# A change to a kernel

A Trainium2 kernel in raw Bass. Each change is traced through the code before it is run; then its result is given, and at the end why.

## The inputs

From the reference program:

~~~python
kernel_name = 'mk_decoder_preln_d2_seqx_r8_9af73f'
~~~

The reference program's inputs, by name, type and shape:

~~~text
x: float32 [64, 64, 128]
ctx_768: float32 [64, 64, 96]
L0_attn_W_in: float32 [512, 128]
L0_attn_conv_w: float32 [256, 1, 4]
L0_attn_conv_b: float32 [256]
L0_attn_W_x: float32 [40, 256]
L0_attn_W_dt: float32 [256, 8]
L0_attn_b_dt: float32 [256]
L0_attn_A_log: float32 [256, 16]
L0_attn_D: float32 [256]
L0_attn_W_out: float32 [128, 256]
L0_xattn_Wq: float32 [128, 128]
L0_xattn_bq: float32 [128]
L0_xattn_Wk: float32 [96, 128]
L0_xattn_bk: float32 [128]
L0_xattn_Wv: float32 [96, 128]
L0_xattn_bv: float32 [128]
L0_xattn_Wo: float32 [128, 128]
L0_xattn_bo: float32 [128]
L0_ffn_Wg: float32 [128, 8]
L0_ffn_W1: float32 [8, 128, 512]
L0_ffn_b1: float32 [8, 512]
L0_ffn_W2: float32 [8, 512, 128]
L0_ffn_b2: float32 [8, 128]
L1_attn_in_proj_weight: float32 [384, 128]
L1_attn_in_proj_bias: float32 [384]
L1_attn_out_proj_weight: float32 [128, 128]
L1_attn_out_proj_bias: float32 [128]
L1_xattn_Wq: float32 [128, 128]
L1_xattn_bq: float32 [128]
L1_xattn_Wk: float32 [96, 128]
L1_xattn_bk: float32 [128]
L1_xattn_Wv: float32 [96, 128]
L1_xattn_bv: float32 [128]
L1_xattn_Wo: float32 [128, 128]
L1_xattn_bo: float32 [128]
L1_ffn_router_w: float32 [8, 128]
L1_ffn_gate_w: float32 [8, 128, 256]
L1_ffn_gate_b: float32 [8, 256]
L1_ffn_up_w: float32 [8, 128, 256]
L1_ffn_up_b: float32 [8, 256]
L1_ffn_down_w: float32 [8, 256, 128]
L1_ffn_down_b: float32 [8, 128]
~~~

## The kernel

This version passes the check below. Parts that the changes do not touch are left out, as marked.

~~~python
import numpy as np
from contextlib import ExitStack
import concourse.bass as bass
from concourse import mybir
BATCH, SEQ, D, DC = 64, 64, 128, 96
TOKENS = BATCH * SEQ
P = 128
GROUP = 512
TILES = GROUP // P
GROUPS = TOKENS // GROUP
EXPERTS = 8
HEADS, HD = 16, 8
LN_EPS = 1e-5
F32 = mybir.dt.float32
BF16 = mybir.dt.bfloat16
I32 = mybir.dt.int32
ALU = mybir.AluOpType
ACT = mybir.ActivationFunctionType
AX = mybir.AxisListType
class Count:
    def __init__(self, sem, base=0):
        self.sem, self.base, self.n = sem, base, 0
    def at(self, n):
        return self.base + n
    def __call__(self, ins):
        ins.then_inc(self.sem, 1)
        self.n += 1
        return ins
def linker(eng, count):
    def link(ins):
        count(ins)
        eng.wait_ge(count.sem, count.at(count.n))
        return ins
    return link
def bc(ap, axis, n):
    ap = ap.unsqueeze(axis)
    shape = list(ap.shape)
    shape[axis] = n
    return ap.broadcast_to(shape)
def rows(dram, g):
    return dram.rearrange("(n p) d -> p n d", p=P)[:, bass.ds(g * TILES, TILES), :]
class Memory:
    def __init__(self, nc, ctx, prefix):
        self.nc, self.ctx, self.prefix = nc, ctx, prefix
        self.sems = []
    def sb(self, name, shape, dt=F32):
        return self.ctx.enter_context(self.nc.sbuf_tensor(f"{self.prefix}_{name}", shape, dt))
    def ps(self, name, shape):
        return self.ctx.enter_context(self.nc.psum_tensor(f"{self.prefix}_{name}", shape, F32))
    def sem(self, name):
        self.sems.append(self.nc.alloc_semaphore(name=f"{self.prefix}_{name}"))
        return self.sems[-1]
    def clear(self):
        self.nc.clear_and_free_semaphores(self.sems)
        self.nc.all_engine_barrier()
class LayerNorm:
    LINKS = 3
# ... lines 58 to 77 left out
def layer_norm_apply(v, x, ln, xn):
    for t in range(TILES):
        ins = v.tensor_scalar(xn[:, t, :], x[:, t, :], ln.mean[:, t:t + 1], ln.rstd[:, t:t + 1],
                              ALU.subtract, ALU.mult)
    return ins
def reach(eng, sem, value):
    if not (isinstance(value, int) and value <= 0):
        eng.wait_ge(sem, value)
def everything(t):
    return t[tuple(slice(None) for _ in t.shape)]
def sequence_rows(dram, half, g, n):
    return dram.rearrange("(s t u) d -> u s t d", u=2, t=BATCH // 2)[half, :, bass.ds(g * TILES, n * TILES), :]
def attention_phase(nc, pre, w, src, dst, ctxT, self_attn=False, guarded=False):
    CLAMP = 10000.0
    C = D if self_attn else DC
    UNITS = 8
    SLOTS = 2 * UNITS
    STEPS = GROUPS // 2
    KEYS = SEQ
    LAG = 2
    SCALE = float(HD) ** -0.5
    HALF = P // 2
    with ExitStack() as ctx:
        m = Memory(nc, ctx, pre)
        ctx.callback(m.clear)
        wq = m.sb("wq", [D, P])
# ... lines 104 to 147 left out
        o_used, rden_done = m.sem("o_used"), m.sem("rden_done")
        ot_psum, ot_ready, y_psum, y_done = m.sem("ot_psum"), m.sem("ot_ready"), m.sem("y_psum"), m.sem("y_done")
        x_out, chain, guard, nan_added = m.sem("x_out"), m.sem("chain"), m.sem("guard"), m.sem("nan_added")
        flag_psum = m.sem("flag_psum")
        block = ctx.enter_context(nc.Block())
        NW = 12
# ... lines 154 to 163 left out
        def two_groups(eng, step):
            step(0, True, False)
            with eng.Fori(1, STEPS - 1) as i:
                step(i, False, False)
            step(STEPS - 1, False, True)
        def at_most(count):
            return min(count, GROUPS) if isinstance(count, int) else count
        def xg(g):
            return x[:, bass.ds(g * TILES, TILES), :]
        loads = [(ident, "ident"), (wq, pre + "_wq"), (wk, pre + "_wk"), (wv, pre + "_wv"), (wo, pre + "_wo"),
                 (bq, pre + "_bq"), (bk, pre + "_bk"), (mask, "mask"), (quarter, "quarter")]
        if guarded:
            loads += [(wv_all, pre + "_wv_all"), (bv_col, pre + "_bv_col")]
        @block.sync
        def _(sp):
            def load(g, n, sem):
                if self_attn:
                    for half in range(2):
                        sp.dma_start(x[half * HALF:(half + 1) * HALF, g * TILES:(g + n) * TILES, :],
                                     sequence_rows(src, half, g, n)).then_inc(sem, 16)
                else:
                    sp.dma_start(x[:, g * TILES:(g + n) * TILES, :],
                                 src.rearrange("(n p) d -> p n d", p=P)[:, g * TILES:(g + n) * TILES, :]
                                 ).then_inc(sem, 16)
            load(0, 1, x_first)
            if not self_attn:
                sp.dma_start(kv[:, :], ctxT).then_inc(kv_in, 16)
            for buf, name in loads[0::2]:
                sp.dma_start(everything(buf), w[name]).then_inc(w_in, 16)
            load(1, GROUPS - 1, x_rest)
            def store(g):
                sp.wait_ge(y_done, g + 1)
                if self_attn:
                    for half in range(2):
                        sp.dma_start(sequence_rows(dst, half, g, 1),
                                     x[half * HALF:(half + 1) * HALF, bass.ds(g * TILES, TILES), :]
                                     ).then_inc(x_out, 16)
                else:
                    sp.dma_start(rows(dst, g), xg(g)).then_inc(x_out, 16)
            sp.wait_ge(x_first, 16 * (2 if self_attn else 1))
            sp.wait_ge(x_rest, 16 * (2 if self_attn else 1))
            with sp.Fori(0, GROUPS) as g:
                store(g)
            sp.wait_ge(x_out, 16 * GROUPS * (2 if self_attn else 1))
        @block.gpsimd
        def _(pool):
            pool.memset(ln.minus_half[:, :], -0.5).then_inc(consts, 1)
            pool.memset(everything(v1), 1.0).then_inc(consts, 1)
            if guarded:
                pool.memset(ones[:, :], 1.0).then_inc(consts, 1)
                pool.memset(nan_sum[:, :], 0.0).then_inc(consts, 1)
            pool.wait_ge(consts, 4 if guarded else 2)
            def rstd(g):
                pool.wait_ge(var_ready, g + 1)
                pool.tensor_tensor(ln.rstd[:, :], ln.var_eps[:, :], ln.minus_half[:, :],
                                   ALU.pow).then_inc(rstd_ready, 1)
            def add_bias(g):
                pool.wait_ge(xn_ready, g + 1)
                pool.tensor_tensor(xg(g), xg(g), bc(bo[:, :], 1, TILES), ALU.add).then_inc(xb_ready, 1)
            def nan_sums(g, par):
                pool.wait_ge(q_ready, g + 1)
                pool.tensor_tensor(nan_sum[:, :], nan_sum[:, :], qT[:, par, 0, :], ALU.add).then_inc(nan_added, 1)
                pool.wait_ge(nan_added, 2 * g + 1)
                pool.wait_ge(k_ready, g + 1)
                pool.tensor_tensor(nan_sum[:, :], nan_sum[:, :], kT[:, par, 0, :], ALU.add).then_inc(nan_added, 1)
                pool.wait_ge(nan_added, 2 * g + 2)
            rstd(0)
            pool.wait_ge(w_in, 16 * NW)
            rstd(1)
            add_bias(0)
            if guarded:
                nan_sums(0, 0)
            def step(i, first, last):
                for s in range(SLOTS):
                    c, u = 2 * i + s // UNITS, s % UNITS
                    if guarded and u == 5 and not (last and s >= UNITS):
                        nan_sums(c + 1, 1 - s // UNITS)
                    if u == 5 and not last:
                        rstd(c + 2)
                    if u == 6 and not (last and s >= UNITS):
                        add_bias(c + 1)
            two_groups(pool, step)
        @block.vector
        def _(v):
# ... lines 248 to 254 left out
            def normal(g):
                reach(v, xT_psum, g)
                v.wait_ge(rstd_ready, g + 1)
                layer_norm_apply(v, xg(g), ln, xn).then_inc(xn_ready, 1)
                v.wait_ge(xn_ready, g + 1)
# ... lines 260 to 314 left out
            def residual(g):
                v.wait_ge(xb_ready, g + 1)
                v.wait_ge(y_psum, g + 1)
                v.tensor_tensor(xg(g), pM[:, 1, :].rearrange("p (t d) -> p t d", d=D), xg(g),
                                ALU.add).then_inc(y_done, 1)
            layer_norm(1, link)
            normal(1)
# ... lines 322 to 326 left out
            LINKS = ln.LINKS
# ... lines 328 to 351 left out
            else:
# ... lines 353 to 365 left out
                for g in range(GROUPS):
                    v.wait_ge(y_psum, g + 1)
                    v.wait_ge(xb_ready, g + 1)
                    v.tensor_tensor(xg(g), pM[:, g % 2, :].rearrange("p (t d) -> p t d", d=D), xg(g),
                                    ALU.add).then_inc(y_done, 1)
        @block.scalar
        def _(act):
            for buf, name in loads[1::2]:
                act.dma_start(everything(buf), w[name]).then_inc(w_in, 16)
            for half in range(2):
                act.dma_start(bv[half * HALF:(half + 1) * HALF, :],
                              w[pre + "_bv"][half].partition_broadcast(HALF)).then_inc(w_in, 16)
            act.dma_start(bo[:, :], w[pre + "_bo"].partition_broadcast(P)).then_inc(w_in, 16)
            act.wait_ge(w_in, 16 * NW)
            act.wait_ge(setup, 1)
# ... lines 381 to 386 left out
            def copy_kv(g):
                if not self_attn:
                    act.wait_ge(kv_in, 16)
                    reach(act, v_psum, g)
                    act.activation(kvg[:, :], kv[:, bass.ds(g * GROUP, GROUP)], ACT.Identity).then_inc(kvg_ready, 1)
            def copy_k(g, par):
                act.wait_ge(k_psum, g + 1)
# ... lines 394 to 409 left out
            def exponent(n, s):
                act.wait_ge(s_used, n + 1)
                act.activation(s_sb[:, s % 4, :], s_sb[:, s % 4, :], ACT.Exp).then_inc(exp_done, 1)
            def copy_pt(n, s):
                act.wait_ge(pt_psum, n + 1)
                reach(act, pv_psum, n - 1)
                act.activation(pt_sb[:, s % 2, :], pPT[:, :], ACT.Identity).then_inc(pt_ready, 1)
            def copy_po(n, s):
                act.wait_ge(pv_psum, n + 1)
                reach(act, o_psum, n - 1)
                act.activation(ot_sb[:, s % 2, :], pOT[:, :], ACT.Identity).then_inc(po_ready, 1)
            def copy_oT(g):
                act.wait_ge(ot_psum, g + 1)
                if guarded:
                    out = oT[:, bass.ds(g * GROUP, GROUP)]
                else:
                    reach(act, y_psum, g)
# ... lines 427 to 457 left out
            N = GROUPS * UNITS
# ... lines 459 to 465 left out
        def _(pe):
# ... lines 467 to 474 left out
            def project_k(g):
# ... lines 476 to 481 left out
                else:
                    reach(pe, y_done, g - 2)
                    reach(pe, v_ready, g)
                pe.matmul(pM[:, 1, :], wk[:, :], (xnT if self_attn else kvg)[:, :],
                          start=True, stop=True).then_inc(k_psum, 1)
            def project_q(g):
                pe.wait_ge(xnT_ready, g + 1)
                pe.matmul(pM[:, 0, :], wq[:, :], xnT[:, :], start=True, stop=True).then_inc(q_psum, 1)
# ... lines 490 to 542 left out
            def project_o(g):
                pe.wait_ge(ot_ready, g + 1)
                pe.wait_ge(v_ready, at_most(g + 3))
                if isinstance(g, int) and g == GROUPS - 1:
                    pe.wait_ge(y_done, g)
                for t in range(TILES):
                    ins = pe.matmul(pM[:, 1, t * P:(t + 1) * P], oT[:, t * P:(t + 1) * P], wo[:, :],
# ... lines 550 to 590 left out
            N = GROUPS * UNITS
# ... lines 592 to 603 left out
            else:
# ... lines 605 to 609 left out
                for g in range(GROUPS):
                    reach(pe, y_done, g - 1)
                    for t in range(TILES):
                        t0 = g * GROUP + t * P
# ... lines 614 to 616 left out
def mamba_phase(nc, pre, w, src, dst):
    N = 16
    RANK = 8
    TAPS = 4
    EXP_AND_LN = "natural_log_exp_and_others"
    PAD = TAPS - 1
    SEQS = GROUP // SEQ
    SLOTS = 2 * N
    STEPS = GROUPS // 2
    XD = 2 * N + RANK
    AHEAD = 3
    with ExitStack() as ctx:
        m = Memory(nc, ctx, pre)
        ctx.callback(m.clear)
        ident = m.sb("ident", [P, P])
# ... lines 632 to 684 left out
        NW = 11
        def two_groups(eng, step):
            step(0, True, False)
            with eng.Fori(1, STEPS - 1) as i:
                step(i, False, False)
            step(STEPS - 1, False, True)
        def at_most(count):
            return min(count, GROUPS) if isinstance(count, int) else count
        def xg(g):
            return x[:, bass.ds(g * TILES, TILES), :]
        @block.sync
        def _(sp):
            def load(g, n, sem):
                sp.dma_start(x[:, g * TILES:(g + n) * TILES, :],
                             src.rearrange("(n p) d -> p n d", p=P)[:, g * TILES:(g + n) * TILES, :]
                             ).then_inc(sem, 16)
            load(0, 1, x_first)
            for buf, name in ((ident, "ident"), (w_in_t, "w_in_t"), (conv_b, "conv_b"), (w_x, "w_x"),
                              (w_dt, "w_dt"), (b_dt, "b_dt"), (a_neg, "a_log"), (d_skip, "d_skip"),
                              (w_out_t, "w_out_t"), (sel, "sel")):
                sp.dma_start(everything(buf), w[name if name == "ident" else f"{pre}_{name}"]).then_inc(w_in, 16)
            sp.dma_start(conv_w[:, :, :, :], w[pre + "_conv_w"].partition_broadcast(P)).then_inc(w_in, 16)
            load(1, GROUPS - 1, x_rest)
            sp.wait_ge(x_first, 16)
            sp.wait_ge(x_rest, 16)
            with sp.Fori(0, GROUPS) as g:
                sp.wait_ge(o_done, g + 1)
                sp.dma_start(rows(dst, g), xg(g)).then_inc(x_out, 16)
            sp.wait_ge(x_out, 16 * GROUPS)
        @block.gpsimd
        def _(pool):
            pool.memset(ln.minus_half[:, :], -0.5).then_inc(consts, 1)
            pool.memset(dA[:, :, :, :, 0:1], 0.0).then_inc(consts, 1)
            pool.memset(xnT[:, :, 0:PAD], 0.0).then_inc(consts, 1)
            pool.wait_ge(consts, 3)
            def rstd(g):
                pool.wait_ge(var_ready, g + 1)
                pool.tensor_tensor(ln.rstd[:, :], ln.var_eps[:, :], ln.minus_half[:, :],
                                   ALU.pow).then_inc(rstd_ready, 1)
            def soft_fix(g):
                pool.wait_ge(ln_ready, g + 1)
                pool.wait_ge(err_ready, g + 1)
                pool.tensor_tensor(lnv[:, :, :], lnv[:, :, :], e1[:, :, :], ALU.subtract).then_inc(fix_ready, 1)
            def times_b(k, s):
                pool.wait_ge(b_ready, k + 1)
                reach(pool, scan_done, k - 3)
                pool.tensor_tensor(dbx[:, s % 4, :, :], u[:, s // N, :, :], bc(b_sb[:, s % 4, :], 1, 2),
                                   ALU.mult).then_inc(dbx_ready, 1)
            rstd(0)
            rstd(1)
            soft_fix(0)
            def step(i, first, last):
                for s in range(SLOTS):
                    c, n = 2 * i + s // N, s % N
                    if n == 0:
                        pool.wait_ge(u_ready, c + 1)
                    times_b(i * SLOTS + s, s)
                    if n == 14 and not last:
                        rstd(c + 2)
                    if n == 14 and not (last and s >= N):
                        soft_fix(c + 1)
            two_groups(pool, step)
# ... lines 747 to 750 left out
            def layer_norm(g, link):
                if isinstance(g, int) and g == 1:
                    v.wait_ge(x_rest, 16)
                layer_norm_stats(v, link, xg(g), ln)
                v.tensor_tensor(ln.var_eps[:, :], ln.m2[:, :], ln.dm2[:, :], ALU.add).then_inc(var_ready, 1)
            def normalised(g):
                reach(v, xT_psum, g)
                v.wait_ge(rstd_ready, g + 1)
                layer_norm_apply(v, xg(g), ln, xn).then_inc(xn_ready, 1)
                v.wait_ge(xn_ready, g + 1)
            def split_rest(g, par):
                v.wait_ge(hi_ready, g + 1)
                v.tensor_tensor(rest[32:64, :], pM[0:32, 0, :], split[0:32, par, :],
                                ALU.subtract).then_inc(rest_ready, 1)
            def split_last(g, par):
                v.wait_ge(mid_ready, g + 1)
                v.tensor_tensor(split[64:96, par, :], rest[32:64, :], split[32:64, par, :],
                                ALU.subtract).then_inc(split_ready, 1)
            def rounding_of_1p(g):
                v.wait_ge(soft_link, 2 * g + 2)
                v.scalar_tensor_tensor(e1[:, :, :], e1p[:, :, :], -1.0, e1[:, :, :], ALU.add,
                                       ALU.subtract).then_inc(err_ready, 1)
            def make_dt(g, par):
                reach(v, da_ready, (g - 1) * N)
                v.wait_ge(fix_ready, g + 1)
                v.wait_ge(relu_ready, g + 1)
                v.tensor_tensor(dt[:, par, :, :], lnv[:, :, :], relu[:, :, :], ALU.add).then_inc(dt_ready, 1)
            def make_u(g, par):
                v.wait_ge(dt_ready, g + 1)
                v.wait_ge(xs_ready, g + 1)
                reach(v, dbx_ready, (g - 1) * N)
                v.tensor_tensor(u[:, par, :, :], dt[:, par, :, :], xs[:, par, :, :], ALU.mult).then_inc(u_ready, 1)
# ... lines 783 to 803 left out
            def gate(g, par):
                v.wait_ge(y_used, g + 1)
                v.wait_ge(zg_ready, g + 1)
                reach(v, o_psum, g)
                v.tensor_tensor(y_gated[:, :, :], y_skip[:, :, :], z_gate[:, :, :], ALU.mult).then_inc(y_ready, 1)
            def residual(g):
                v.wait_ge(o_psum, g + 1)
                v.tensor_tensor(xg(g), pM[:, 1, :].rearrange("p (t d) -> p t d", d=D), xg(g),
                                ALU.add).then_inc(o_done, 1)
# ... lines 813 to 875 left out
            def copy_z(g, half):
                reach(act, zg_ready, g)
                act.wait_ge(z_psum, 2 * g + half + 1)
                act.activation(z[:, half, :], pM[:, 1 - half, :], ACT.Identity).then_inc(z_ready, 1)
            def silu_z(g):
                act.wait_ge(z_ready, 2 * g + 2)
                reach(act, y_ready, g)
                act.activation(z_gate[:, :, :], z[:, :, :], ACT.Silu).then_inc(zg_ready, 1)
# ... lines 884 to 895 left out
            def split_second(g, par):
                act.wait_ge(rest_ready, g + 1)
                act.activation(split[32:64, par, :], rest[32:64, :], ACT.Identity).then_inc(mid_ready, 1)
# ... lines 899 to 909 left out
            def logarithm(g):
                act.wait_ge(soft_link, 2 * g + 2)
                act.activation(lnv[:, :, :], e1p[:, :, :], ACT.Ln).then_inc(ln_ready, 1)
# ... lines 913 to 919 left out
            def copy_b(k, s):
                act.wait_ge(b_psum, k + 1)
                reach(act, dbx_ready, k - 3)
                act.activation(b_sb[:, s % 4, :], pB[:, s % 2, :], ACT.Identity).then_inc(b_ready, 1)
# ... lines 924 to 959 left out
        def _(pe):
# ... lines 961 to 967 left out
            def project_z(g, half):
                pe.wait_ge(relu_ready, g + 1)
                pe.matmul(pM[:, 1 - half, :].rearrange("p (b t) -> p b t", t=SEQ), w_in_t[:, 2 + half, :],
                          xnT[:, :, PAD:PAD + SEQ], start=True, stop=True).then_inc(z_psum, 1)
# ... lines 972 to 991 left out
            def send_b(k, s):
                reach(pe, b_ready, k - 1)
                pe.matmul(pB[:, s % 2, :], sel_bf[:, s % N, :], split[:, s // N, :], start=True,
                          stop=True).then_inc(b_psum, 1)
            def send_c(k, s):
                reach(pe, hc_ready, k - 1)
                pe.matmul(pC[:, s % 2, :], sel_bf[:, N + s % N, :], split[:, s // N, :], start=True,
                          stop=True).then_inc(c_psum, 1)
# ... lines 1000 to 1034 left out
                    if n == N - AHEAD and not (last and half == 1):
                        pe.wait_ge(split_ready, c + 2)
                    if not (last and s >= SLOTS - AHEAD):
                        send_b(k + AHEAD, (s + AHEAD) % SLOTS)
                    if not (first and s < 1):
                        send_c(k - 1, (s - 1) % SLOTS)
                    if not (first and s < 3):
                        add_state(k - 3, (s - 3) % SLOTS, c if n >= 3 else c - 1)
                    if not (last and half == 1):
                        if n == 0:
                            turn_x(c + 1)
                        if n in (2, 3):
                            project_x(c + 1, 0, (0, 1) if n == 2 else (2, 3))
                        if n in (4, 5):
                            project_x(c + 1, 1, (0, 1) if n == 4 else (2, 3))
                        if n == 7:
                            project_bcdt(c + 1, 1 - half)
                        if n == 10:
                            project_dt(c + 1)
                        if n == 13:
                            project_z(c + 1, 0)
                            project_z(c + 1, 1)
                    if n == 8 and not (first and half == 0):
                        project_out(c - 1)
            two_groups(pe, step)
            K = GROUPS * N
            send_c(K - 1, SLOTS - 1)
            for k in range(K - 3, K):
                add_state(k, k % SLOTS, GROUPS - 1)
            project_out(GROUPS - 1)
BLOCK = 256
SUBS = BLOCK // P
BLOCKS = 2 * TOKENS // BLOCK + EXPERTS - 1
CAP = TOKENS + BLOCK
ROW = D + 4
FAR = float(2 ** 20)
def sparse_ffn_phase(nc, pre, w, src, dst, gated):
    HC = 2 if gated else 4
    MM = 4
    E = EXPERTS
    W1, W2 = MM * P, HC * D
    WCAT = W1 + W2 + MM + D
    TPG = TILES * E
    XBUFS, WBUFS = 8, 5
    LANES = GROUPS * TILES
    slots = nc.dram_tensor(f"{pre}_slots", (E * CAP + BLOCK, ROW), F32).ap()
    answers = nc.dram_tensor(f"{pre}_answers", (2 * TOKENS, D), F32).ap()
    with ExitStack() as ctx:
        m = Memory(nc, ctx, pre)
        ctx.callback(m.clear)
        ident = m.sb("ident", [P, P])
        tri = m.sb("tri", [P, P])
        tri_bf = m.sb("tri_bf", [P, P], BF16)
        ones_bf = m.sb("ones_bf", [P, P], BF16)
        wr = m.sb("wr", [D, E])
        rev = m.sb("rev", [P, E])
        region = m.sb("region", [P, E])
        ids = m.sb("ids", [P, GROUPS, 2, TILES], I32)
        plan = m.sb("plan", [1, 16 + E * E + BLOCKS])
        x = m.sb("x", [P, GROUPS * TILES, D])
        stats = m.sb("stats", [P, LANES, 6])
        ln_sum, mean, diff, m2, dm2, var_eps, rstd, minus_half = (
            m.sb(k, [P, LANES]) for k in ("ln_sum", "mean", "diff", "m2", "dm2", "var_eps", "rstd", "minus_half"))
        line = m.sb("line", [P, GROUPS, 2, TILES, ROW])
        pad = m.sb("pad", [P, SUBS, ROW])
        xnT = m.sb("xnT", [D, 2, GROUP])
        lgs = m.sb("lgs", [P, GROUPS, TILES, E])
        max2 = m.sb("max2", [P, GROUPS, TILES])
        max1, kmax1, kmax2 = (m.sb(f"r1_{i}", [P, TILES]) for i in range(3))
        key1, l2, key2, full = (m.sb(f"r8_{i}", [P, TILES, E]) for i in range(4))
        oh = m.sb("oh", [P, 2, TILES, E])
        both = m.sb("both", [P, 2, TILES, E], BF16)
        tile_sum = m.sb("tile_sum", [P, E])
        carry = m.sb("carry", [P, GROUPS + 1, E])
        carry_bf = m.sb("carry_bf", [P, 2, E], BF16)
        at = m.sb("at", [P, 2, TILES, E])
        at_sum = m.sb("at_sum", [P, 2, TILES])
        pos = m.sb("pos", [P, GROUPS, 2, TILES], I32)
        count = m.sb("count", [1, E])
        tail = m.sb("tail", [1, E], I32)
        over = m.sb("over", [1, E, 16])
        nblk = m.sb("nblk", [1, E])
        upto = m.sb("upto", [1, E, E])
        incl = m.sb("incl", [1, E])
        past = m.sb("past", [1, BLOCKS, E])
        which = m.sb("which", [1, BLOCKS])
        before = m.sb("before", [1, BLOCKS])
        table = m.sb("table", [1, 2, BLOCKS], I32)
        weight = m.sb("weight", [P, GROUPS * TILES, 2])
        e2 = m.sb("e2", [P, GROUPS * TILES])
        ex = m.sb("ex", [P, GROUPS * TILES, E]) if gated else None
        zsum = m.sb("zsum", [P, GROUPS * TILES])
        wbuf = m.sb("wbuf", [P, WBUFS, WCAT])
        xblk = m.sb("xblk", [P, XBUFS, SUBS, ROW])
        xT = m.sb("xT", [D, 2, BLOCK])
        hT = m.sb("hT", [P, 2, HC, BLOCK])
        sg = m.sb("sg", [P, 2, HC, BLOCK]) if gated else None
        yblk = m.sb("yblk", [P, XBUFS, SUBS, D])
        ya = m.sb("ya", [P, GROUPS * TILES, 2, D])
        bank = m.ps("bank", [P, 8, GROUP])
        T0, L0, R0 = 0, 2, 4
        H0, Y0, X0 = 0, 4, 6
        consts_in, x_first, x_rest = m.sem("consts_in"), m.sem("x_first"), m.sem("x_rest")
        consts, bf_ready, ids_done = m.sem("consts"), m.sem("bf_ready"), m.sem("ids_done")
        var_ready, rstd_ready, xn_ready = m.sem("var_ready"), m.sem("rstd_ready"), m.sem("xn_ready")
        xT_psum, xnT_ready, twin_ready = m.sem("xT_psum"), m.sem("xnT_ready"), m.sem("twin_ready")
        lg_psum, both_ready, rank_psum, pos_ready = (m.sem("lg_psum"), m.sem("both_ready"), m.sem("rank_psum"),
                                                     m.sem("pos_ready"))
        chain, scattered, pads_in = m.sem("chain"), m.sem("scattered"), m.sem("pads_in")
        count_psum, tail_ready, table_ready = m.sem("count_psum"), m.sem("tail_ready"), m.sem("table_ready")
        exp_ready = m.sem("exp_ready")
        wblk_in = [m.sem(f"wblk_in{i}") for i in range(WBUFS)]
        xblk_in = [m.sem(f"xblk_in{i}") for i in range(XBUFS)]
        y_out = [m.sem(f"y_out{i}") for i in range(XBUFS)]
        bT_psum, bT_ready, h_psum, act_done = (m.sem("bT_psum"), m.sem("bT_ready"), m.sem("h_psum"),
                                               m.sem("act_done"))
        gated_done, y_psum, y_done = m.sem("gated_done"), m.sem("y_psum"), m.sem("y_done")
        ya_in = [m.sem(f"ya_in{i}") for i in range(GROUPS)]
        sum_done, x_out = m.sem("sum_done"), m.sem("x_out")
        block = ctx.enter_context(nc.Block())
        func = ACT.Silu if gated else ACT.Gelu_apprx_tanh
        NW = 7
        def ring_uses(i, n):
            return (BLOCKS - i + n - 1) // n
        @block.sync
        def _(sp):
            def load(g, n, sem):
                sp.dma_start(x[:, g * TILES:(g + n) * TILES, :],
                             src.rearrange("(n p) d -> p n d", p=P)[:, g * TILES:(g + n) * TILES, :]
                             ).then_inc(sem, 16)
            load(0, 1, x_first)
            for buf, name in ((ident, "ident"), (wr, pre + "_wr"), (rev, "rev"), (tri, "tri"), (region, "region"),
                              (ids, "ids"), (plan, "plan")):
                sp.dma_start(everything(buf), w[name]).then_inc(consts_in, 16)
            load(1, GROUPS - 1, x_rest)
            sp.wait_ge(consts, 3)
            sp.dma_start(slots[E * CAP:E * CAP + BLOCK, :].rearrange("(p s) c -> p s c", s=SUBS),
                         pad[:, :, :]).then_inc(pads_in, 16)
            sp.wait_ge(tail_ready, 1)
            for e in range(E):
                t = sp.value_load(tail[0:1, e:e + 1], min_val=0, max_val=E * CAP - BLOCK)
                sp.dma_start(slots[bass.ds(t, BLOCK), :].rearrange("(p s) c -> p s c", s=SUBS),
                             pad[:, :, :]).then_inc(pads_in, 16)
            sp.wait_ge(table_ready, 1)
            for j in range(BLOCKS):
                e = sp.value_load(table[0:1, 1, j:j + 1], min_val=0, max_val=E - 1)
                r = sp.value_load(table[0:1, 0, j:j + 1], min_val=0, max_val=E * CAP // P)
                if j == 0:
                    sp.wait_ge(pads_in, 16 * (E + 1))
                    sp.wait_ge(scattered, 16 * 2 * GROUPS * TILES)
                if j >= XBUFS:
                    sp.wait_ge(y_out[j % XBUFS], 16 * SUBS * (j // XBUFS))
                sp.dma_start(xblk[:, j % XBUFS, :, :],
                             slots.rearrange("(s p) c -> p s c", p=P)[:, bass.ds(r, SUBS), :]
                             ).then_inc(xblk_in[j % XBUFS], 16)
                if j >= WBUFS:
                    sp.wait_ge(y_done, j - WBUFS + 1)
                sp.dma_start(wbuf[:, j % WBUFS, :],
                             w[pre + "_wcat"].rearrange("e p c -> p e c")[:, bass.ds(e, 1), :].rearrange(
                                 "p e c -> p (e c)")).then_inc(wblk_in[j % WBUFS], 16)
            for i in range(XBUFS):
                sp.wait_ge(y_out[i], 16 * SUBS * ring_uses(i, XBUFS))
            for g in range(GROUPS):
                sp.dma_start(ya[:, g * TILES:(g + 1) * TILES, :, :],
                             answers.rearrange("(n p k) d -> p n k d", p=P, k=2)[:, g * TILES:(g + 1) * TILES, :, :]
                             ).then_inc(ya_in[g], 16)
            for g in range(GROUPS):
                sp.wait_ge(sum_done, g + 1)
                sp.dma_start(dst.rearrange("(n p) d -> p n d", p=P)[:, g * TILES:(g + 1) * TILES, :],
                             x[:, g * TILES:(g + 1) * TILES, :]).then_inc(x_out, 16)
            sp.wait_ge(x_out, 16 * GROUPS)
        @block.gpsimd
        def _(pool):
            pool.memset(minus_half[:, :], -0.5).then_inc(consts, 1)
            pool.memset(pad[:, :, 0:D], 0.0).then_inc(consts, 1)
            pool.memset(pad[:, :, D:ROW].bitcast(I32), 2 * TOKENS).then_inc(consts, 1)
            pool.memset(ones_bf[:, :], 1.0).then_inc(consts, 1)
            pool.memset(line[:, :, :, :, D:ROW], 0.0).then_inc(consts, 1)
            pool.memset(carry[:, 0, :], 0.0).then_inc(consts, 1)
            pool.wait_ge(consts, 6)
            for part, (lo, hi) in enumerate(((0, TILES), (TILES, LANES))):
                pool.wait_ge(var_ready, part + 1)
                pool.tensor_tensor(rstd[:, lo:hi], var_eps[:, lo:hi], minus_half[:, lo:hi],
                                   ALU.pow).then_inc(rstd_ready, 1)
            pool.wait_ge(consts_in, 16 * NW)
            pool.tensor_copy(line[:, :, :, :, D:D + 1].bitcast(I32).rearrange("p g k t o -> p g k (t o)"),
                             ids[:, :, :, :]).then_inc(ids_done, 1)
            pool.wait_ge(ids_done, 1)
            for g in range(GROUPS):
                pool.wait_ge(pos_ready, g + 1)
                pool.wait_ge(xn_ready, g + 1)
                for k in range(2):
                    if k == 1:
                        pool.wait_ge(twin_ready, g + 1)
                    for t in range(TILES):
                        pool.indirect_dma_start(slots, bass.IndirectOffsetOnAxis(pos[:, g, k, t:t + 1], 0),
                                                line[:, g, k, t, :], None, bounds_check=E * CAP - 1,
                                                oob_is_err=False).then_inc(scattered, 16)
            for j in range(BLOCKS):
                pool.wait_ge(y_done, j + 1)
                for s in range(SUBS):
                    pool.indirect_dma_start(
                        answers, bass.IndirectOffsetOnAxis(xblk[:, j % XBUFS, s, D:D + 1].bitcast(I32), 0),
                        yblk[:, j % XBUFS, s, :], None, bounds_check=2 * TOKENS - 1,
                        oob_is_err=False).then_inc(y_out[j % XBUFS], 16)
        @block.vector
        def _(v):
            link = linker(v, Count(chain, 0))
            def layer_norm(lo, hi):
                for n in range(lo, hi):
                    ins = v.bn_stats(stats[:, n, :], x[:, n, :])
                link(ins)
                v.tensor_tensor(ln_sum[:, lo:hi], stats[:, lo:hi, 1], stats[:, lo:hi, 4], ALU.add)
                v.tensor_tensor(diff[:, lo:hi], stats[:, lo:hi, 1], stats[:, lo:hi, 4], ALU.subtract)
                link(v.tensor_tensor(m2[:, lo:hi], stats[:, lo:hi, 2], stats[:, lo:hi, 5], ALU.add))
                v.tensor_scalar(mean[:, lo:hi], ln_sum[:, lo:hi], 0.5, None, ALU.mult)
                v.tensor_scalar(m2[:, lo:hi], m2[:, lo:hi], 1.0 / D, LN_EPS, ALU.mult, ALU.add)
                link(v.scalar_tensor_tensor(dm2[:, lo:hi], diff[:, lo:hi], 0.25, diff[:, lo:hi], ALU.mult, ALU.mult))
                v.tensor_tensor(var_eps[:, lo:hi], m2[:, lo:hi], dm2[:, lo:hi], ALU.add).then_inc(var_ready, 1)
            def normal(g):
                v.wait_ge(rstd_ready, 1 if g == 0 else 2)
                for t in range(TILES):
                    n = g * TILES + t
                    ins = v.tensor_scalar(line[:, g, 0, t, 0:D], x[:, n, :], mean[:, n:n + 1], rstd[:, n:n + 1],
                                          ALU.subtract, ALU.mult)
                ins.then_inc(xn_ready, 1)
            def choose(g):
                v.wait_ge(lg_psum, g + 1)
                lg = bank[:, L0 + g % 2, 0:TPG].rearrange("p (t e) -> p t e", e=E)
                revt = bc(rev[:, :], 1, TILES)
                oh1, oh2 = oh[:, 0, :, :], oh[:, 1, :, :]
                link(v.tensor_reduce(max1[:, :], lg, AX.X, ALU.max))
                link(v.tensor_tensor(lgs[:, g, :, :], lg, bc(max1[:, :], 2, E), ALU.subtract))
                link(v.scalar_tensor_tensor(key1[:, :, :], lgs[:, g, :, :], 0.0, revt, ALU.is_ge, ALU.mult))
                link(v.tensor_reduce(kmax1[:, :], key1[:, :, :], AX.X, ALU.max))
                link(v.tensor_tensor(oh1, key1[:, :, :], bc(kmax1[:, :], 2, E), ALU.is_equal))
                link(v.scalar_tensor_tensor(l2[:, :, :], oh1, -3e38, lgs[:, g, :, :], ALU.mult, ALU.add))
                link(v.tensor_reduce(max2[:, g, :], l2[:, :, :], AX.X, ALU.max))
                link(v.tensor_tensor(key2[:, :, :], l2[:, :, :], bc(max2[:, g, :], 2, E), ALU.is_equal))
                link(v.tensor_tensor(key2[:, :, :], key2[:, :, :], revt, ALU.mult))
                link(v.tensor_reduce(kmax2[:, :], key2[:, :, :], AX.X, ALU.max))
                link(v.tensor_tensor(oh2, key2[:, :, :], bc(kmax2[:, :], 2, E), ALU.is_equal))
                if g >= 2:
                    v.wait_ge(rank_psum, g - 1)
                v.tensor_copy(carry_bf[:, g % 2, :], carry[:, g, :])
                v.tensor_tensor(both[:, g % 2, :, :], oh1, oh2, ALU.add).then_inc(both_ready, 1)
                v.wait_ge(both_ready, g + 1)
                link(v.tensor_reduce(tile_sum[:, :], both[:, g % 2, :, :].rearrange("p t e -> p e t"), AX.X,
                                     ALU.add))
                link(v.tensor_tensor(carry[:, g + 1, :], carry[:, g, :], tile_sum[:, :], ALU.add))
            def place(g):
                v.wait_ge(rank_psum, g + 1)
                rank = bank[:, R0 + g % 2, 0:TPG].rearrange("p (t e) -> p t e", e=E)
                link(v.tensor_tensor(full[:, :, :], rank, bc(region[:, :], 1, TILES), ALU.add))
                link(v.tensor_tensor(at[:, :, :, :], oh[:, :, :, :], bc(full[:, :, :], 1, 2), ALU.mult))
                link(v.tensor_reduce(at_sum[:, :, :], at[:, :, :, :], AX.X, ALU.add))
                v.tensor_scalar(pos[:, g, :, :], at_sum[:, :, :], FAR, None, ALU.add).then_inc(pos_ready, 1)
            v.wait_ge(x_first, 16)
            layer_norm(0, TILES)
            v.wait_ge(consts, 6)
            v.wait_ge(consts_in, 16 * NW)
            v.tensor_copy(tri_bf[:, :], tri[:, :]).then_inc(bf_ready, 1)
            normal(0)
            v.wait_ge(x_rest, 16)
            layer_norm(TILES, LANES)
            for g in range(GROUPS):
                if g + 1 < GROUPS and g > 0:
                    normal(g + 1)
                choose(g)
                if g == 0:
                    normal(1)
                place(g)
            v.wait_ge(count_psum, 1)
            link(v.tensor_copy(count[:, :], bank[0:1, R0, 256:256 + E]))
            v.scalar_tensor_tensor(tail[:, :], region[0:1, :], FAR, count[:, :], ALU.add,
                                   ALU.add).then_inc(tail_ready, 1)
            link(v.tensor_tensor(over[:, :, :], bc(count[:, :], 2, 16), bc(plan[0:1, 0:16], 1, E), ALU.is_gt))
            link(v.tensor_reduce(nblk[:, :], over[:, :, :], AX.X, ALU.add))
            link(v.tensor_tensor(upto[:, :, :], plan[0:1, 16:16 + E * E].rearrange("p (a b) -> p a b", b=E),
                                 bc(nblk[:, :], 1, E), ALU.mult))
            link(v.tensor_reduce(incl[:, :], upto[:, :, :], AX.X, ALU.add))
            turn = plan[0:1, 16 + E * E:16 + E * E + BLOCKS]
            link(v.tensor_tensor(past[:, :, :], bc(turn, 2, E), bc(incl[:, :], 1, BLOCKS), ALU.is_ge))
            link(v.tensor_reduce(which[:, :], past[:, :, :], AX.X, ALU.add))
            link(v.tensor_tensor(past[:, :, :], past[:, :, :], bc(nblk[:, :], 1, BLOCKS), ALU.mult))
            link(v.tensor_reduce(before[:, :], past[:, :, :], AX.X, ALU.add))
            link(v.tensor_tensor(before[:, :], turn, before[:, :], ALU.subtract))
            link(v.tensor_scalar(before[:, :], before[:, :], float(SUBS), None, ALU.mult))
            link(v.scalar_tensor_tensor(before[:, :], which[:, :], float(CAP // P), before[:, :], ALU.mult, ALU.add))
            v.tensor_scalar(table[:, 0, :], before[:, :], float(E * CAP // P), None, ALU.min)
            v.tensor_scalar(table[:, 1, :], which[:, :], float(E - 1), None, ALU.min).then_inc(table_ready, 1)
            v.wait_ge(exp_ready, 1)
            if gated:
                link(v.tensor_reduce(zsum[:, :], ex[:, :, :], AX.X, ALU.add))
                link(v.scalar_tensor_tensor(zsum[:, :], zsum[:, :], 1e-9, e2[:, :], ALU.mult, ALU.add))
                link(v.tensor_scalar(zsum[:, :], zsum[:, :], 1.0, None, ALU.add))
            else:
                link(v.tensor_scalar(zsum[:, :], e2[:, :], 1.0, None, ALU.add))
            link(v.reciprocal(weight[:, :, 0], zsum[:, :]))
            link(v.tensor_tensor(weight[:, :, 1], e2[:, :], weight[:, :, 0], ALU.mult))
            def gate_up(j):
                for c in range(HC):
                    if c == 0:
                        v.wait_ge(act_done, j + 1)
                        v.wait_ge(h_psum, 2 * j + 2)
                        reach(v, y_psum, j - 1)
                    ins = v.scalar_tensor_tensor(
                        hT[:, j % 2, c, :], bank[:, H0 + 2 * (j % 2) + 1, c * BLOCK:(c + 1) * BLOCK],
                        wbuf[:, j % WBUFS, W1 + W2 + HC + c:W1 + W2 + HC + c + 1], sg[:, j % 2, c, :],
                        ALU.add, ALU.mult)
                ins.then_inc(gated_done, 1)
            def answer(j):
                v.wait_ge(y_psum, j + 1)
                reach(v, y_out[j % XBUFS], 16 * SUBS * (j // XBUFS))
                v.tensor_tensor(yblk[:, j % XBUFS, :, :],
                                bank[:, Y0 + j % 2, 0:BLOCK].rearrange("p (s d) -> p s d", d=D),
                                bc(wbuf[:, j % WBUFS, W1 + W2 + MM:WCAT], 1, SUBS), ALU.add).then_inc(y_done, 1)
            for j in range(BLOCKS):
                if gated:
                    gate_up(j)
                    if j >= 1:
                        answer(j - 1)
                else:
                    answer(j)
            if gated:
                answer(BLOCKS - 1)
            for g in range(GROUPS):
                v.wait_ge(ya_in[g], 16)
                for k in range(2):
                    for t in range(g * TILES, (g + 1) * TILES):
                        ins = v.scalar_tensor_tensor(x[:, t, :], ya[:, t, k, :], weight[:, t, k:k + 1], x[:, t, :],
                                                     ALU.mult, ALU.add)
                    if k == 0:
                        link(ins)
                ins.then_inc(sum_done, 1)
        @block.scalar
        def _(act):
            for g in range(GROUPS):
                act.wait_ge(xT_psum, g + 1)
                reach(act, lg_psum, g - 1)
                act.activation(xnT[:, g % 2, :], bank[:, T0 + g % 2, :], ACT.Identity).then_inc(xnT_ready, 1)
                act.activation(line[:, g, 1, :, 0:D], line[:, g, 0, :, 0:D], ACT.Identity).then_inc(twin_ready, 1)
            act.wait_ge(pos_ready, GROUPS)
            ins = act.activation(e2[:, :], max2[:, :, :].rearrange("p g t -> p (g t)"), ACT.Exp)
            if gated:
                ins = act.activation(ex[:, :, :].rearrange("p n e -> p (n e)"),
                                     lgs[:, :, :, :].rearrange("p g t e -> p (g t e)"), ACT.Exp)
            ins.then_inc(exp_ready, 1)
            def copy_bT(j):
                act.wait_ge(bT_psum, j + 1)
                reach(act, h_psum, 2 * (j - 1))
                act.activation(xT[:, j % 2, :], bank[:, X0 + j % 2, 0:BLOCK], ACT.Identity).then_inc(bT_ready, 1)
            copy_bT(0)
            copy_bT(1)
            for j in range(BLOCKS):
                if gated:
                    act.wait_ge(h_psum, 2 * j + 1)
                    reach(act, gated_done, j - 1)
                else:
                    reach(act, y_psum, j - 1)
                for c in range(HC):
                    if not gated and c % 2 == 0:
                        act.wait_ge(h_psum, 2 * j + c // 2 + 1)
                    ins = act.activation((sg if gated else hT)[:, j % 2, c, :],
                                         bank[:, H0 + 2 * (j % 2) + c // 2, c % 2 * BLOCK:(c % 2 + 1) * BLOCK], func,
                                         bias=wbuf[:, j % WBUFS, W1 + W2 + c:W1 + W2 + c + 1])
                    if c % 2 == 1:
                        ins.then_inc(act_done, 1)
                if j + 2 < BLOCKS:
                    copy_bT(j + 2)
        @block.tensor
        def _(pe):
            pe.wait_ge(consts_in, 16 * NW)
            def turn_x(g):
                pe.wait_ge(xn_ready, g + 1)
                reach(pe, xnT_ready, g - 1)
                for t in range(TILES):
                    ins = pe.transpose(bank[:, T0 + g % 2, t * P:(t + 1) * P], line[:, g, 0, t, 0:D], ident[:, :])
                ins.then_inc(xT_psum, 1)
            def logits(g):
                pe.wait_ge(xnT_ready, g + 1)
                reach(pe, both_ready, g - 1)
                for t in range(TILES):
                    ins = pe.matmul(bank[:, L0 + g % 2, t * E:(t + 1) * E], xnT[:, g % 2, t * P:(t + 1) * P], wr[:, :],
                                    start=True, stop=True)
                ins.then_inc(lg_psum, 1)
            def ranks(g):
                pe.wait_ge(both_ready, g + 1)
                reach(pe, pos_ready, g - 1)
                out = bank[:, R0 + g % 2, 0:TPG].rearrange("p (t e) -> p t e", e=E)
                pe.matmul(out, tri_bf[:, :], both[:, g % 2, :, :], start=True, stop=False)
                pe.matmul(out, ones_bf[:, :], bc(carry_bf[:, g % 2, :], 1, TILES), start=False, stop=False)
                for t in range(TILES - 1):
                    ins = pe.matmul(out[:, t + 1:TILES, :], ones_bf[:, :],
                                    bc(both[:, g % 2, t, :], 1, TILES - 1 - t), start=False, stop=(t == TILES - 2))
                ins.then_inc(rank_psum, 1)
            turn_x(0)
            pe.wait_ge(bf_ready, 1)
            for g in range(GROUPS):
                logits(g)
                if g + 1 < GROUPS:
                    turn_x(g + 1)
                ranks(g)
            last = (GROUPS - 1) % 2
            out = bank[:, R0, 256:256 + E]
            pe.wait_ge(pos_ready, GROUPS - 1)
            pe.matmul(out, ones_bf[:, :], carry_bf[:, last, :], start=True, stop=False)
            for t in range(TILES):
                ins = pe.matmul(out, ones_bf[:, :], both[:, last, t, :], start=False, stop=(t == TILES - 1))
            ins.then_inc(count_psum, 1)
            def turn_block(j):
                pe.wait_ge(xblk_in[j % XBUFS], 16 * (j // XBUFS + 1))
                reach(pe, bT_ready, j - 1)
                for s in range(SUBS):
                    ins = pe.transpose(bank[:, X0 + j % 2, s * P:(s + 1) * P], xblk[:, j % XBUFS, s, 0:D], ident[:, :])
                ins.then_inc(bT_psum, 1)
            def hidden(j):
                pe.wait_ge(bT_ready, j + 1)
                pe.wait_ge(wblk_in[j % WBUFS], 16 * (j // WBUFS + 1))
                for b in range(2):
                    if gated and b == 1:
                        reach(pe, gated_done, j - 1)
                    else:
                        reach(pe, act_done, (j - 1) if gated else 2 * (j - 2) + b + 1)
                    for c in (2 * b, 2 * b + 1):
                        ins = pe.matmul(bank[:, H0 + 2 * (j % 2) + b, c % 2 * BLOCK:(c % 2 + 1) * BLOCK],
                                        wbuf[:, j % WBUFS, c * P:(c + 1) * P], xT[:, j % 2, :], start=True, stop=True)
                    ins.then_inc(h_psum, 1)
            def output(j):
                if gated:
                    pe.wait_ge(gated_done, j + 1)
                else:
                    pe.wait_ge(act_done, 2 * j + 2)
                reach(pe, y_done, j - 1)
                for s in range(SUBS):
                    for c in range(HC):
                        ins = pe.matmul(bank[:, Y0 + j % 2, s * P:(s + 1) * P], hT[:, j % 2, c, s * P:(s + 1) * P],
                                        wbuf[:, j % WBUFS, W1 + c * D:W1 + (c + 1) * D],
                                        start=(c == 0), stop=(c == HC - 1))
                ins.then_inc(y_psum, 1)
            turn_block(0)
            turn_block(1)
            hidden(0)
            for j in range(BLOCKS):
                if j + 2 < BLOCKS:
                    turn_block(j + 2)
                if j + 1 < BLOCKS:
                    hidden(j + 1)
                output(j)
def decoder_program(nc, w, y):
    between = [nc.dram_tensor(f"x_{i}", (TOKENS, D), F32).ap() for i in range(5)]
    mamba_phase(nc, "M", w, w["x"], between[0])
    attention_phase(nc, "X0", w, between[0], between[1], w["ctxT"], guarded=True)
    sparse_ffn_phase(nc, "F0", w, between[1], between[2], gated=False)
    attention_phase(nc, "S1", w, between[2], between[3], None, self_attn=True)
    attention_phase(nc, "X1", w, between[3], between[4], w["ctxT"])
    sparse_ffn_phase(nc, "F1", w, between[4], y, gated=True)
def layouts(i):
    f = {
        "x": i["x"].reshape(TOKENS, D),
        "ctxT": i["ctx_768"].reshape(TOKENS, DC).T,
        "ident": np.eye(P, dtype=np.float32),
        "mask": (np.arange(P)[:, None] // HD % 4 == np.arange(4)[None]).astype(np.float32),
        "quarter": (np.arange(P)[:, None] // 32 == np.arange(4)[None]).astype(np.float32),
        "rev": np.broadcast_to(np.arange(EXPERTS, 0, -1, dtype=np.float32), (P, EXPERTS)),
        "M_sel": (np.arange(96)[:, None] % 32 == np.arange(32)[None]).astype(np.float32),
    }
    n = "L0_attn_"
    f["M_w_in_t"] = i[n + "W_in"].T.reshape(D, 4, P)
    f["M_conv_w"] = i[n + "conv_w"].reshape(2, P, 4).transpose(2, 0, 1)
    f["M_conv_b"] = i[n + "conv_b"].reshape(2, P).T
    f["M_w_x"] = np.roll(i[n + "W_x"].T, -8, axis=1).reshape(2, P, 40).transpose(1, 0, 2)
    f["M_w_dt"] = i[n + "W_dt"].T.reshape(8, 2, P)
    f["M_b_dt"] = i[n + "b_dt"].reshape(2, P).T
    f["M_a_log"] = i[n + "A_log"].reshape(2, P, 16).transpose(1, 0, 2)
    f["M_d_skip"] = i[n + "D"].reshape(2, P).T
    f["M_w_out_t"] = i[n + "W_out"].T.reshape(2, P, D).transpose(1, 0, 2)
    def by_parity(a):
        return a.reshape(len(a), HEADS // 2, 2, HD).transpose(0, 2, 1, 3).reshape(len(a), 2, D // 2)
    for pre, n in (("X0", "L0_xattn_"), ("X1", "L1_xattn_")):
        f[pre + "_wq"], f[pre + "_wk"], f[pre + "_wo"] = i[n + "Wq"], i[n + "Wk"], i[n + "Wo"]
        f[pre + "_wv"], f[pre + "_bv"] = by_parity(i[n + "Wv"]), by_parity(i[n + "bv"][None])[0]
        f[pre + "_bq"], f[pre + "_bk"], f[pre + "_bo"] = i[n + "bq"][:, None], i[n + "bk"][:, None], i[n + "bo"]
    f["X0_wv_all"], f["X0_bv_col"] = i["L0_xattn_Wv"], i["L0_xattn_bv"][:, None]
    wt = i["L1_attn_in_proj_weight"].reshape(HEADS, 3, HD, D)
    bt = i["L1_attn_in_proj_bias"].reshape(HEADS, 3, HD)
    f["S1_wq"], f["S1_wk"] = (wt[:, k].reshape(P, D).T for k in range(2))
    f["S1_wv"] = by_parity(wt[:, 2].reshape(P, D).T)
    f["S1_wo"] = i["L1_attn_out_proj_weight"].T
    f["S1_bq"], f["S1_bk"] = (bt[:, k].reshape(P)[:, None] for k in range(2))
    f["S1_bv"], f["S1_bo"] = by_parity(bt[:, 2].reshape(1, P))[0], i["L1_attn_out_proj_bias"]
    token = (np.arange(GROUPS * TILES)[None] * P + np.arange(P)[:, None]).reshape(P, GROUPS, 1, TILES)
    f["ids"] = (2 * token + np.arange(2)[:, None]).astype(np.int32)
    f["tri"] = np.triu(np.ones((P, P), np.float32), 1)
    f["region"] = np.broadcast_to(np.arange(EXPERTS, dtype=np.float32) * CAP - FAR, (P, EXPERTS))
    f["plan"] = np.concatenate([np.arange(16) * BLOCK, np.tri(EXPERTS).ravel(), np.arange(BLOCKS)])[None].astype(np.float32)
    def concatenated(up, b_up, down, b_down):
        e = EXPERTS
        down = down.reshape(e, -1, P, D).transpose(0, 2, 1, 3).reshape(e, P, -1)
        return np.concatenate([up, down, b_up.reshape(e, 4, P).transpose(0, 2, 1),
                               np.broadcast_to(b_down[:, None], (e, P, D))], 2)
    n = "L0_ffn_"
    f["F0_wr"] = i[n + "Wg"]
    f["F0_wcat"] = concatenated(i[n + "W1"], i[n + "b1"], i[n + "W2"], i[n + "b2"])
    n = "L1_ffn_"
    f["F1_wr"] = i[n + "router_w"].T
    f["F1_wcat"] = concatenated(np.concatenate([i[n + "gate_w"], i[n + "up_w"]], 2),
                                np.concatenate([i[n + "gate_b"], i[n + "up_b"]], 1), i[n + "down_w"], i[n + "down_b"])
    return {k: np.ascontiguousarray(a) for k, a in f.items()}
def kernel(**inputs):
    import concourse.bacc as _bacc
    from concourse.bass_utils import run_bass_kernel_spmd as _run
    nc = _bacc.Bacc("TRN2", target_bir_lowering=False, num_devices=1)
    arrays, w = {}, {}
    for name, a in layouts({k: np.asarray(a) for k, a in inputs.items()}).items():
        arrays[f"in_{name}"] = a
        w[name] = nc.dram_tensor(f"in_{name}", a.shape, mybir.dt.from_np(a.dtype), kind="ExternalInput").ap()
    y = nc.dram_tensor("out", (TOKENS, D), F32, kind="ExternalOutput").ap()
# ... lines 1553 to 1556 left out
~~~

## The check

Each version is built for the chip and then run in the instruction-level simulator with its race detector on. The run must end, and the outputs must be finite and agree with the reference within bounds. A version can fail by a data race, a semaphore race, a deadlock, NaN or inf, wrong values, a read of memory that it has not written, or a refusal by the build. The simulator fills memory that was never written with NaN and refuses most reads of bytes that still belong to an earlier tile.

## Change 1, to the kernel above

~~~diff
--- before.py
+++ after.py
@@ -1177,7 +1177,6 @@
                              pad[:, :, :]).then_inc(pads_in, 16)
             sp.wait_ge(table_ready, 1)
             for j in range(BLOCKS):
-                e = sp.value_load(table[0:1, 1, j:j + 1], min_val=0, max_val=E - 1)
                 r = sp.value_load(table[0:1, 0, j:j + 1], min_val=0, max_val=E * CAP // P)
                 if j == 0:
                     sp.wait_ge(pads_in, 16 * (E + 1))
@@ -1187,11 +1186,6 @@
                 sp.dma_start(xblk[:, j % XBUFS, :, :],
                              slots.rearrange("(s p) c -> p s c", p=P)[:, bass.ds(r, SUBS), :]
                              ).then_inc(xblk_in[j % XBUFS], 16)
-                if j >= WBUFS:
-                    sp.wait_ge(y_done, j - WBUFS + 1)
-                sp.dma_start(wbuf[:, j % WBUFS, :],
-                             w[pre + "_wcat"].rearrange("e p c -> p e c")[:, bass.ds(e, 1), :].rearrange(
-                                 "p e c -> p (e c)")).then_inc(wblk_in[j % WBUFS], 16)
             for i in range(XBUFS):
                 sp.wait_ge(y_out[i], 16 * SUBS * ring_uses(i, XBUFS))
             for g in range(GROUPS):
@@ -1384,6 +1378,16 @@
                 act.wait_ge(bT_psum, j + 1)
                 reach(act, h_psum, 2 * (j - 1))
                 act.activation(xT[:, j % 2, :], bank[:, X0 + j % 2, 0:BLOCK], ACT.Identity).then_inc(bT_ready, 1)
+            def load_weights(j):
+                if j >= WBUFS:
+                    act.wait_ge(y_done, j - WBUFS + 1)
+                e = act.value_load(table[0:1, 1, j:j + 1], min_val=0, max_val=E - 1)
+                act.dma_start(wbuf[:, j % WBUFS, :],
+                              w[pre + "_wcat"].rearrange("e p c -> p e c")[:, bass.ds(e, 1), :].rearrange(
+                                  "p e c -> p (e c)")).then_inc(wblk_in[j % WBUFS], 16)
+            act.wait_ge(table_ready, 1)
+            for j in range(WBUFS - 1):
+                load_weights(j)
             copy_bT(0)
             copy_bT(1)
             for j in range(BLOCKS):
@@ -1402,6 +1406,8 @@
                         ins.then_inc(act_done, 1)
                 if j + 2 < BLOCKS:
                     copy_bT(j + 2)
+                if j + WBUFS - 1 < BLOCKS:
+                    load_weights(j + WBUFS - 1)
         @block.tensor
         def _(pe):
             pe.wait_ge(consts_in, 16 * NW)
~~~

### Trace

1. Hunks in order.
 - Hunk 1, sync loop of `sparse_ffn_phase`: removes `e = sp.value_load(table[0:1, 1, j:j + 1], ...)`. The `r` load from `table[0:1, 0, ...]` stays.
 - Hunk 2, sync: removes the `y_done` wait and the DMA into `wbuf[:, j % WBUFS, :]` that increments `wblk_in[j % WBUFS]`.
 - Hunk 3, scalar: adds `load_weights(j)` (wait on `y_done`, value load from `table`, DMA into `wbuf`), a wait `table_ready >= 1`, and loads for j = 0..3 before `copy_bT(0)`.
 - Hunk 4, scalar loop: adds `load_weights(j + 4)` at the end of each trip while j + 4 < BLOCKS.
 - No tile shape, PSUM bank or semaphore allocation changes.

2. Coverage. BLOCKS = 2*4096/256 + 8 - 1 = 39. The prologue issues 0, 1, 2, 3. Trip 0 issues 4, trip 1 issues 5, trip 17 issues 21, trip 34 issues 38, and trip 35 stops because 39 < 39 is false. Each of 0..38 is issued once, in order. The slots are j % 5, and PE's `pe.wait_ge(wblk_in[j % WBUFS], 16 * (j // WBUFS + 1))` counts match: slot 3 gets blocks 3, 8, ..., 38, eight increments of 16, and hidden(38) waits for 16*(7+1) = 128. The counts close.

3. Is the new operand legal and written? `table[:, 1, :]` is written by the Vector instruction that carries `.then_inc(table_ready, 1)`. Act waits for `table_ready >= 1` before any value load, so row 1 is complete. Nothing later in the phase writes `table`. Row 0, which sync still reads, keeps sync's own `table_ready` wait. The value `e` is loaded on act and used by a DMA issued on act, so no register crosses engines. The DMA is a plain fp32 HBM to SBUF copy without cast or accumulate; the Trainium skill's DMA page gives both SP and ACT as hardware-descriptor issuers for plain copies. The destination is 128 partitions, with 512 + 256 + 4 + 128 = 900 floats per row when gated and 512 + 512 + 4 + 128 = 1156 otherwise. The source slice has the same extent as before, and `e` is capped at 7. This closes.

4. Does the new `table_ready` wait on act form a cycle with Vector? Vector reaches `table_ready` after `count_psum`, which needs PE's last rank matmuls and the carry values. Act's earlier contributions are `xnT_ready`, `twin_ready` and `exp_ready`, all issued before the new wait. Vector's `v.wait_ge(exp_ready, 1)` comes after `table_ready`, and act's `ins.then_inc(exp_ready, 1)` comes before the new wait. PE's path to `count_psum` waits on `pos_ready` and `both_ready`, with no `bT_ready` before it. Act is not needed between, so there is no cycle.

5. Can sync's first block load need something act now delays? Sync at j = 0 waits for `pads_in` 16*9 and `scattered` 16*64 = 1024. The scatters need `pos_ready`, `xn_ready` and `twin_ready`, all complete without `load_weights`. Then xblk 0..7 issue without a ring wait. PE runs turn_block(0), turn_block(1) (the latter needs `bT_ready >= 0`, trivial), and hidden(0) needs `bT_ready >= 1` and `wblk_in[0] >= 16`. Act has issued weights 0..3 with no `y_done` wait, since j < 5, and then copy_bT(0). This closes.

6. Does the `y_done` wait inside act deadlock, ungated? At the end of trip j, act waits for `y_done >= (j+4) - 5 + 1 = j`.
 - Trip 0: block 4, no wait.
 - Trip 1: block 5, `y_done >= 1`, i.e. answer(0). It needs output(0), which needs `act_done >= 2`, given in act trip 0. PE's order at j=0 is turn_block(2), hidden(1), output(0). hidden(1) needs `bT_ready >= 2` from the prologue and weights 1, plus `act_done >= 2*(1-2)+b+1`, at most 0. All are available.
 - Trip 17: block 21, `y_done >= 17`, answer(16). Before this wait act has passed copy_bT(19), whose `bT_psum >= 20` comes from turn_block(19) in PE trip 17, after output(16). So output(16) is already issued.
 - Vector's answer(16) also waits for `y_out[0] >= 32*2 = 64`, from scatters of blocks 0 and 8, which need `y_done >= 9`. That is behind.
 - Trip 34: block 38, `y_done >= 34`, same pattern.
 
 No wait depends on later act work.

7. The gated phase delays answer(j-1) until after gate_up(j). Is that past act's position? gate_up(j) needs `act_done >= j + 1` (HC = 2 gives one increment per trip), supplied by act trip j before the load wait; `h_psum >= 2j + 2`; and `y_psum >= j - 1`. For j = 1: hidden(1) b=1 needs `gated_done >= 0`, then gate_up(1), then answer(0) with output(0), which needed `gated_done >= 1` from gate_up(0). So `y_done` reaches 1. For j = 34: answer(33) follows gate_up(34), whose `act_done` is 35 after trip 34's activations. The act block ahead of the wait includes everything required. This closes.

8. Does an earlier reader of a `wbuf` slot race with the new DMA? Block 5 overwrites slot 0 after `y_done >= 1`. The readers of block 0 are PE hidden(0) and output(0), act's bias, Vector's gate_up bias when gated, and answer(0)'s down bias. The answer waits for `y_psum >= 1`; output waits for `act_done >= 2` or `gated_done >= 1`; gate_up waits for act. PE matmuls complete in program order per the Trainium skill's TensorE page. Therefore `y_done = 1` covers all of them. Act's own bias reads are covered by this chain, not merely by queue order. Closed by `act.wait_ge(y_done, j - WBUFS + 1)`.

9. Could two DMAs share one `wblk_in` semaphore in flight? The DMA page warns about that. Block 5's increment on slot 0 is issued only after answer(0), and hidden(0) waited for the full 16 of block 0. At most one is in flight per slot. At the end PE has waited for the last load of each slot (blocks 34..38), so no increment is outstanding when `m.clear` runs.

10. Did the removed sync wait protect anything else? Sync may now run further ahead with xblk. Block 8 into slot 0 waits for `y_out[0] >= 32`, meaning both scatters of block 0 have landed; those follow `y_done >= 1`, hence after PE's transpose and yblk's write. Scatter index reads of `xblk` are complete too. `xblk_in[0]` had its 16 consumed by turn_block(0). For block 38, slot 6 waits for 32*4 = 128, from blocks 6, 14, 22, 30. The xblk ring stands on its own wait, and the final `y_out` waits before the `ya` loads are unchanged.

11. Does DMA order between queues matter? Weights and xblk land independently; PE waits for `xblk_in` and `wblk_in` separately, and act reads bias only after `h_psum`, behind PE's `wblk_in` wait. This closes.

12. Weighing: no fault appears. The riskiest new access is act's DMA into a reused `wbuf` slot from within the loop that also feeds `act_done`; it is ordered by the `y_done` wait, and steps 6 and 7 show that wait is always satisfiable. What remains is builder behaviour of a value load on act, which nothing printed contradicts. The forecast is a pass.

Verdict before the run: it passes the check (chance of passing: 94 in 100).

### Result

The version passed the check. It also gave the right result on a Trainium2 chip.

## Why change 1 passed

A near version deadlocked:

~~~text
DeadlockException: Deadlock detected!
simulate(): machine quiescent with 21 timeline(s) still parked — deadlock:
  Core 0: DVE waits for ACT, ACT waits for DVE.
  The program has branches, so an instruction said to be still to come may never run.
  Core 0: DVE is stuck at I-17906 (EventSemaphore, just before kernel.py:1335): F1_act_done (Sem147) is 1 and must be >= 2. ACT I-18416 (Activation, kernel.py:1404) would add 1, but comes 6 instructions after I-18401, where ACT is stuck; 37 more instructions would add to it.
[cut]
~~~

From that version to this one:

~~~diff
--- before.py
+++ after.py
@@ -1392,6 +1392,4 @@
             copy_bT(1)
             for j in range(BLOCKS):
-                if j + WBUFS - 1 < BLOCKS:
-                    load_weights(j + WBUFS - 1)
                 if gated:
                     act.wait_ge(h_psum, 2 * j + 1)
@@ -1409,4 +1407,6 @@
                 if j + 2 < BLOCKS:
                     copy_bT(j + 2)
+                if j + WBUFS - 1 < BLOCKS:
+                    load_weights(j + WBUFS - 1)
         @block.tensor
         def _(pe):
~~~

The easiest place to break was the position of `load_weights(j + WBUFS - 1)` in act's loop. In trip j it waits for `y_done >= j`, which `answer(j - 1)` raises. In the gated phase Vector runs `gate_up(j)` first and `answer(j - 1)` second, and `gate_up(j)` opens with `v.wait_ge(act_done, j + 1)`. Only act's trip j activations supply that count. Here the load stands after them and after `copy_bT(j + 2)`, so `act_done` reaches j + 1 before act can block.

The near version called it at the top of the trip. Trip 0 loads block 4 with no wait. Trip 1 loads block 5 and needs `y_done >= 1`, while Vector sits in `gate_up(1)`. The message matches: `F1_act_done` is 1 and must be >= 2, and the activation that would add 1 comes later on the stuck ACT. The 1 + 37 increments still owed are trips 1 to 38. The first such call in the ungated phase could clear, since `answer(0)` there needs only trip 0's two `act_done` increments; the reported hang is in F1.

The deciding rule comes from the code: an in-order engine must issue what its awaited partner needs before it waits. The message confirms it.

The trace in hindsight. Step 7 decided it: it orders `gate_up(j)` before `answer(j-1)` and notes `act_done` is "supplied by act trip j before the load wait", which is exactly what the near version broke. Recounted: 39 blocks, eight loads in slot 3 giving 128, `y_done >= j` in trip j, rows of 900 and 1156 floats, and 128 for block 38's `y_out` wait all hold. The simulator pass and the right chip result settle the doubt left in step 12 about a value load on act. No step rested on left-out lines.

To carry over. When a DMA with a buffer-reuse wait moves onto a compute engine's in-order stream, trace what the awaited count needs from that same engine, in each variant (here gated and ungated), and check that it is issued before the wait.
